# A change to a kernel

A Trainium2 kernel in raw Bass. Each change is traced through the code before it is run; then its result is given, and at the end why.

## The inputs

The reference program's inputs, by name, type and shape:

~~~text
x: float32 [4, 256, 256]
itok_BxS_13_99985: int32 [4, 256]
ctx_2048: float32 [4, 256, 256]
itok_BxS_0_1023: int32 [4, 256]
mask_BxSx4224_bf0: bool [4, 256, 528]
L0_ffn_gate_w: float32 [256, 768]
L0_ffn_up_w: float32 [256, 768]
L0_ffn_down_w: float32 [768, 256]
L0_ffn_gate_scale: float32 [768]
L0_ffn_up_scale: float32 [768]
L0_ffn_down_scale: float32 [256]
L1_ffn_w1: float32 [704, 256]
L1_ffn_w2: float32 [256, 704]
L1_ffn_w3: float32 [704, 256]
L2_xattn_wq: float32 [256, 256]
L2_xattn_wk: float32 [256, 256]
L2_xattn_wv: float32 [256, 256]
L2_xattn_wo: float32 [256, 256]
L2_ffn_gate_w: float32 [1024, 256]
L2_ffn_gate_b: float32 [1024]
L2_ffn_val_w: float32 [1024, 256]
L2_ffn_val_b: float32 [1024]
L2_ffn_out_w: float32 [256, 1024]
L2_ffn_out_b: float32 [256]
L3_xattn_W_kvc: float32 [256, 64]
L3_xattn_W_dq: float32 [256, 96]
L3_xattn_W_uq: float32 [96, 2048]
L3_xattn_W_qr: float32 [96, 1024]
L3_xattn_W_uk: float32 [64, 2048]
L3_xattn_W_kr: float32 [64, 64]
L3_xattn_W_uv: float32 [64, 2048]
L3_xattn_W_o: float32 [2048, 256]
L3_ffn_gate_w: float32 [256, 64]
L3_ffn_gate_proj_w: float32 [64, 256, 96]
L3_ffn_up_proj_w: float32 [64, 256, 96]
L3_ffn_down_proj_w: float32 [64, 96, 256]
~~~

## The kernel

This version passes the check below. Parts that the changes do not touch are left out, as marked.

~~~python
from contextlib import ExitStack
import numpy as np
import concourse.bass as bass
from concourse import mybir
F32 = mybir.dt.float32
F32R = mybir.dt.float32r
BF16 = mybir.dt.bfloat16
F16 = mybir.dt.float16
FP8 = mybir.dt.float8e4
I32 = mybir.dt.int32
U32 = mybir.dt.uint32
ALU = mybir.AluOpType
# ... lines 13 to 16 left out
D = 256
# ... lines 18 to 23 left out
CAP = 192
FIRST, LAST = 4, 62
# ... lines 26 to 42 left out
        self.sem, self.base = sem, base
    def at(self, n):
        return self.sem, self.base + n
# ... lines 46 to 60 left out
        self.nc, self.at = nc, at
# ... lines 62 to 73 left out
NW, NX, NY, AHEAD = 12, 6, 8, 1
def memory(nc, ctx, m):
    m.B = [ctx.enter_context(nc.psum_tensor(f"bank{i}", [P, 512], F32)) for i in range(8)]
# ... lines 77 to 83 left out
    m.ident, m.ones, m.before = [a(n, [P, P]) for n in ("ident", "ones", "before")]
# ... lines 85 to 180 left out
    a.at = al.at
# ... lines 182 to 253 left out
    m.sg7 = [a(f"sg7{i}", [96, 512]) for i in range(3)]
    m.h7 = [a(f"h7{i}", [96, 512]) for i in range(3)]
    m.h7h, m.h7l = [[a(f"h7{n}{i}", [96, 512], F32R) for i in range(3)] for n in "hl"]
    assert a.at == rest + NW * 5120 + 12 * 2048
    m.xe7 = a("xe7", [P, NX, 3, ROW])
    m.x7h, m.x7l = [[a(f"x7{n}{i}", [P, 2, 2 * CAP], F32R) for i in range(3)] for n in "hl"]
# ... lines 260 to 298 left out
def mm3(T, out, lh, ll, rh, rl, first, last, **kw):
    T.matmul(out, lh, rh, start=first, stop=False, **kw)
    T.matmul(out, lh, rl, start=False, stop=False, **kw)
    return T.matmul(out, ll, rh, start=False, stop=last, **kw)
# ... lines 303 to 307 left out
class Norm:
# ... lines 309 to 317 left out
        V, m = self.nc.vector, self.m
# ... lines 319 to 323 left out
        V, m = self.nc.vector, self.m
# ... lines 325 to 328 left out
        G, m = self.nc.gpsimd, self.m
# ... lines 330 to 333 left out
        V, m = self.nc.vector, self.m
# ... lines 335 to 341 left out
        G, m = self.nc.gpsimd, self.m
# ... lines 343 to 347 left out
        A, m = self.nc.scalar, self.m
# ... lines 349 to 353 left out
        G, m = self.nc.gpsimd, self.m
# ... lines 355 to 362 left out
    def tensor_turn(self, g):
        T, m = self.nc.tensor, self.m
        T.wait_ge(*self.applied(g))
        if g >= 2:
            T.wait_ge(*self.htl.at(g - 1))
        for c in range(2):
            for j in range(2):
                i = T.transpose(m.B[g % 2][:, c * 256 + j * 128:c * 256 + j * 128 + 128],
                                m.HN[:, 2 * g + j, c * 128:c * 128 + 128], m.ident[:])
        i.then_inc(self.tr.sem, 1)
    def scalar_high(self, g):
        A, m = self.nc.scalar, self.m
# ... lines 375 to 377 left out
    def vector_low(self, g):
        V, m = self.nc.vector, self.m
        w = slice(256 * g, 256 * g + 256)
        V.wait_ge(*self.hth.at(g + 1))
        V.tensor_tensor(m.HTl[:, :, w], m.B[g % 2][:].rearrange("p (c n) -> p c n", c=2),
                        m.HTh[:, :, w].bitcast(F32), ALU.subtract).then_inc(self.htl.sem, 1)
# ... lines 384 to 391 left out
def begin(nc, io, m, sig):
# ... lines 393 to 400 left out
        S = nc.sync
# ... lines 402 to 420 left out
    def gpsimd():
        G, c = nc.gpsimd, m.const
        G.memset(m.ident[:], 0.0).then_inc(c.sem, 1)
        G.wait_ge(*c.at(1))
        G.affine_select(out=m.ident[:], in_=m.ident[:], compare_op=ALU.not_equal, fill=1.0, base=0,
                        pattern=[[-1, P]], channel_multiplier=1).then_inc(c.sem, 1)
# ... lines 427 to 433 left out
        G.affine_select(out=m.before[:], in_=m.ones[:], compare_op=ALU.is_ge, fill=0.0, base=-1,
                        pattern=[[1, P]], channel_multiplier=-1).then_inc(c.sem, 1)
# ... lines 436 to 440 left out
        G.tensor_copy(m.identb[:], m.ident[:]).then_inc(c.sem, 1)
        G.wait_ge(*c.at(14))
    return {"sync": sync, "gpsimd": gpsimd}
def l0x(nc, io, m, sig):
    T, V, A, G, B = nc.tensor, nc.vector, nc.scalar, nc.gpsimd, m.B
# ... lines 446 to 449 left out
    up, gate, hid, hidh, hidl, down = [sig(n, c) for n, c in (
# ... lines 451 to 488 left out
    def tensor_up(n):
        T.wait_ge(*norm.htl.at(2 * n + 2))
        T.wait_ge(*m.ctl.at(1))
        for f in range(2):
# ... lines 493 to 496 left out
            i.then_inc(up.sem, 1)
    def few_bank(e):
        return B[2 + e // 2][:, e % 2 * 256:e % 2 * 256 + 256].rearrange("p (f n) -> p f n", f=2)
    def tensor_up_few(part):
        if part == 0:
            T.wait_ge(*rowl.at(1))
            T.wait_ge(*hid.at(2))
# ... lines 504 to 521 left out
    def tensor_down(n):
        T.wait_ge(*hidl.at(2 * n + 2))
        if n == 0:
            T.wait_ge(*norm.htl.at(4))
        for j in range(2):
            b = 4 * n + j
            for i2 in range(2):
                q = (2 * j + i2) * 128
                for f in range(2):
                    i = mm3(T, B[b][:, i2 * 256:i2 * 256 + 256], m.u0h[n][:, f, q:q + 128], m.u0l[n][:, f, q:q + 128],
                            m.CTh[:, 3, f, :], m.CTl[:, 3, f, :], f == 0, f == 1)
            i.then_inc(down.sem, 1)
# ... lines 534 to 573 left out
    def scalar_gate(n):
        for f in range(2):
            A.wait_ge(*up.at(2 * n + f + 1))
            if n:
                A.wait_ge(*hid.at(f + 1))
            A.activation(m.sl[f][:], B[2 + 2 * n + f][:], ACT.Silu).then_inc(gate.sem, 1)
    def scalar_high(n):
        for f in range(2):
            A.wait_ge(*hid.at(2 * n + f + 1))
# ... lines 583 to 587 left out
    def scalar_gate_few(part):
        A.wait_ge(*upc.at(part + 1))
        A.activation(m.slc[:, part_of(part)], few_banks(part), ACT.Silu).then_inc(gatec.sem, 1)
# ... lines 591 to 658 left out
    def vector_hidden(n):
        for f in range(2):
            V.wait_ge(*gate.at(2 * n + f + 1))
            V.tensor_tensor(m.u0[n][:, f, :], B[2 + 2 * n + f][:], m.sl[f][:], ALU.mult).then_inc(hid.sem, 1)
# ... lines 663 to 769 left out
def l0x_wide(nc, io, m, sig):
    T, V, A, G, B = nc.tensor, nc.vector, nc.scalar, nc.gpsimd, m.B
# ... lines 772 to 775 left out
    up, gate, hid, hidh, hidl, down = [sig(n, 16) for n in ("up", "gate", "hid", "hid_hi", "hid_lo", "down")]
# ... lines 777 to 781 left out
    def tensor_up(k):
# ... lines 783 to 787 left out
        for f in range(2):
# ... lines 789 to 792 left out
            i.then_inc(up.sem, 1)
    def tensor_down(k):
        n, e = divmod(k, 4)
        T.wait_ge(*hidl.at(2 * k + 2))
        for j in range(2):
            b = (0, 1, 6, 7)[(2 * k + j) % 4]
            if k == 0:
                T.wait_ge(*norm.htl.at(3 + j))
            if k == 6:
                T.wait_ge(*nxt.htl.at(1 + j))
            for i2 in range(2):
                q = (2 * j + i2) * 128
                for f in range(2):
                    i = mm3(T, B[b][:, i2 * 256:i2 * 256 + 256], m.u0h[k % 2][:, f, q:q + 128],
                            m.u0l[k % 2][:, f, q:q + 128], m.CTh[:, e, f, :], m.CTl[:, e, f, :], f == 0, f == 1)
            i.then_inc(down.sem, 1)
# ... lines 809 to 825 left out
    def scalar():
# ... lines 827 to 833 left out
        for k in range(8):
            for f in range(2):
                A.wait_ge(*up.at(2 * k + f + 1))
                A.activation(m.sl[f][:], B[bank(k, f)][:], ACT.Silu).then_inc(gate.sem, 1)
                A.wait_ge(*hid.at(2 * k + f + 1))
# ... lines 839 to 879 left out
    def vector():
# ... lines 881 to 895 left out
        for k in range(9):
# ... lines 897 to 907 left out
            if k < 8:
                for f in range(2):
                    V.wait_ge(*gate.at(2 * k + f + 1))
                    V.tensor_tensor(m.u0[k % 2][:, f, :], B[bank(k, f)][:], m.sl[f][:],
                                    ALU.mult).then_inc(hid.sem, 1)
# ... lines 913 to 939 left out
def l0f(nc, io, m, sig):
    T, V, A, G, S, B = nc.tensor, nc.vector, nc.scalar, nc.gpsimd, nc.sync, m.B
# ... lines 942 to 947 left out
    up, gate, hid, hidh, hidl = [sig(n, 12) for n in ("up", "gate", "hid", "hid_hi", "hid_lo")]
# ... lines 949 to 952 left out
    before = m.l0x_over
# ... lines 954 to 968 left out
    def tensor_up(k):
# ... lines 970 to 975 left out
        if k >= 2:
            T.wait_ge(*hid.at(k - 1))
        c6 = slice(i6 * 128, i6 * 128 + 128)
        w = slice(n * 512, n * 512 + 512)
        for bank, wt in ((bg, gwv), (bu, uwv)):
# ... lines 981 to 984 left out
        i.then_inc(up.sem, 1)
    def tensor_down(q):
        n, f = divmod(q, 6)
        T.wait_ge(*hidl.at(q + 1))
        if q == 0:
            T.wait_ge(*norm.htl.at(4))
        if q == 6:
            T.wait_ge(*scaled.at(4))
        for i in range(4):
            c = slice(i * 128, i * 128 + 128)
            T.matmul(B[down_bank[i]][:, 0:256], m.hh[:, q % 4, c], dwv[:, f, :], start=(f == 0), stop=False)
            r = T.matmul(B[down_bank[i]][:, 0:256], m.hl[:, q % 4, c], dwv[:, f, :], start=False, stop=(f == 5))
            if f == 5:
                r.then_inc(down.sem, 1)
        if f < 5:
            r.then_inc(part.sem, 1)
# ... lines 1001 to 1012 left out
    def scalar():
        A.wait_ge(*m.ld_scale.at(48))
        A.wait_ge(*m.ld_ctx.at(16))
        for k in range(12):
            A.wait_ge(*up.at(k + 1))
            A.activation(m.sg0[k % 2][:], B[2 + 2 * (k % 2)][:], ACT.Silu,
                         scale=m.gs[:, k % 6:k % 6 + 1]).then_inc(gate.sem, 1)
# ... lines 1020 to 1023 left out
            A.wait_ge(*hid.at(k + 1))
# ... lines 1025 to 1032 left out
    def vector():
        V.wait_ge(*m.ld_scale.at(48))
        for k in range(12):
# ... lines 1036 to 1039 left out
            V.wait_ge(*gate.at(k + 1))
            if k >= 3:
                V.wait_ge(*hidl.at(k - 2))
            V.scalar_tensor_tensor(m.hf[k % 3][:], B[3 + 2 * (k % 2)][:], m.us[:, k % 6:k % 6 + 1],
                                   m.sg0[k % 2][:], ALU.mult, ALU.mult).then_inc(hid.sem, 1)
# ... lines 1045 to 1082 left out
def l1x(nc, io, m, sig):
    T, V, A, G, S, B = nc.tensor, nc.vector, nc.scalar, nc.gpsimd, nc.sync, m.B
    norm, prev = m.next_norm, m.xfinal
# ... lines 1086 to 1099 left out
    def sync():
        S.wait_ge(*prev(NT - 1))
# ... lines 1102 to 1106 left out
        for s in range(2):
            half = slice(64 * s, 64 * s + 64)
            S.dma_start(m.cosa[half, :], io["cosa"][half, s, :]).then_inc(m.tabld.sem, 16)
# ... lines 1110 to 1177 left out
    def tensor_turn(k):
        t, heads = pair(k)
        for i in heads:
            T.wait_ge(*ex.at(2 * k + i % 2 + 1))
            if k >= 1:
                T.wait_ge(*pt.at(2 * k + i % 2 - 1))
            for nn in range(2):
                for mc in range(2):
                    ins = T.transpose(B[4 + i % 2][:, nn * 256 + mc * 128:nn * 256 + mc * 128 + 128],
                                      m.p2[2 * (k % 3) + i % 2][:, mc, nn * 128:nn * 128 + 128], m.ident[:])
            ins.then_inc(tr.sem, 1)
# ... lines 1189 to 1337 left out
def bitffn(nc, io, m, sig, f, hid, names, kidx, missing, bias, beside):
    T, V, A, G, S, B = nc.tensor, nc.vector, nc.scalar, nc.gpsimd, nc.sync, m.B
    nh, nk = hid // 2, (hid + 127) // 128
    norm, prev = m.next_norm, m.xfinal
# ... lines 1342 to 1348 left out
    xq, xt, xqt, dm = [sig(n, NT) for n in ("x_quant", "x_quant_T", "x_quant_T_sbuf", "down")]
    hmx, hmc, hrc, dh, hq, ht, hqt = [sig(n, NT) for n in (
        "h_max", "h_clip", "h_recip", "h_scale", "h_quant", "h_quant_T", "h_quant_T_sbuf")]
    up, gate, hd = [sig(n, 2 * NT) for n in ("up", "gate", "hid_p" if bias else "hid")]
# ... lines 1353 to 1355 left out
    def sync():
        S.wait_ge(*prev(NT - 1))
        beside["sync"]()
    def tensor_up(t, halves=(0, 1)):
# ... lines 1360 to 1364 left out
        for c2 in halves:
# ... lines 1366 to 1375 left out
            r.then_inc(up.sem, 1)
    def tensor_turn_x(t):
# ... lines 1378 to 1388 left out
        xl = low_half(f.xf[t % 3][:], D)
        for c in range(2):
            i = T.transpose(pb[:, c * 128:c * 128 + 128], xl[:, c * 128:c * 128 + 128], m.identb[:])
        i.then_inc(xt.sem, 1)
# ... lines 1393 to 1401 left out
    def tensor_down(t):
        T.wait_ge(*hqt.at(t + 1))
        if t == 0 and bias:
            T.wait_ge(*m.latents_read)
        if t:
            T.wait_ge(*x.at(t))
        for c in range(nk):
            k = min(128, hid - 128 * c)
            i = T.matmul(B[7][:, 0:D], f.hqt[t % 2][0:k, c, :], wd[0:k, c, :], start=(c == 0), stop=(c == nk - 1))
        i.then_inc(dm.sem, 1)
# ... lines 1412 to 1429 left out
    def scalar_gate(t):
        if t % 2 == 0:
            A.wait_ge(*dg.at(t // 2 + 1))
        for c2 in range(2):
            A.wait_ge(*up.at(2 * t + c2 + 1))
            A.activation(f.sg[c2][:], B[2 + 2 * c2][:, 0:nh], ACT.Silu, scale=f.dg[:, t:t + 1]).then_inc(gate.sem, 1)
    def scalar_turned_x(t):
        A.wait_ge(*xt.at(t + 1))
# ... lines 1438 to 1450 left out
    def scalar_round_x(t):
        A.wait_ge(*rc.at(t // 2 + 1))
        if t >= 3:
            A.wait_ge(*xt.at(t - 2))
# ... lines 1455 to 1484 left out
    def vector_up(t):
# ... lines 1486 to 1489 left out
        for c2 in range(2):
            w = slice(c2 * nh, c2 * nh + nh)
            V.wait_ge(*gate.at(2 * t + c2 + 1))
# ... lines 1493 to 1578 left out
def l2x(nc, io, m, sig):
    T, V, A, G, S, B = nc.tensor, nc.vector, nc.scalar, nc.gpsimd, nc.sync, m.B
    norm, prev = m.next_norm, m.xfinal
# ... lines 1582 to 1644 left out
    def tensor_turn(k):
        b = 2 + k % 2
        T.wait_ge(*ex.at(k + 1))
        if k >= 2:
            T.wait_ge(*ptl.at(k - 1))
        else:
            T.wait_ge(*pjl.at(9 + k))
        for c in range(4):
            i = T.transpose(B[b][:, c * 128:c * 128 + 128], m.p4[k % 2][:, c * 128:c * 128 + 128], m.ident[:])
        i.then_inc(tr.sem, 1)
    def tensor_out(g):
# ... lines 1656 to 1659 left out
        for dc in range(2):
            d = slice(dc * 128, dc * 128 + 128)
            for c in range(4):
                vh = m.CNh[:, 2 * g + c, d] if c < 2 else m.vnh[:, 2 * g + c - 2, d]
                vl = m.CNl[:, 2 * g + c, d] if c < 2 else m.vnl[:, 2 * g + c - 2, d]
                i = mm3(T, B[b][:, dc * 256:dc * 256 + 256], vh, vl, m.pt4h[g % 2][:, c, :], m.pt4l[g % 2][:, c, :],
                        c == 0, c == 3)
        i.then_inc(pv.sem, 1)
    def tensor_y(g):
        b = 6 + g % 2
        T.wait_ge(*ol.at(g + 1))
        for j in range(2):
            for dc in range(2):
                i = mm3(T, B[b][:, j * 256:j * 256 + 256], m.ot4h[g % 2][:, dc, j * 128:j * 128 + 128],
# ... lines 1674 to 1696 left out
    def scalar():
# ... lines 1698 to 1704 left out
        for k in range(NT + 3):
# ... lines 1706 to 1709 left out
            if 1 <= k < NT + 1:
                q = k - 1
                g, j = divmod(q, 2)
# ... lines 1713 to 1729 left out
    def vector():
        ffn = m.ahead[1024]
        norm.vector_rest(prev)
        for i, src, hi, lo in projected():
            if i == 2:
                norm.vector_low(3)
            V.wait_ge(*pjh.at(i + 1))
            V.tensor_tensor(lo, src, hi.bitcast(F32), ALU.subtract).then_inc(pjl.sem, 1)
        for k in range(NT + 3):
# ... lines 1739 to 1748 left out
            if 1 <= k < NT + 1:
                q = k - 1
                g, j = divmod(q, 2)
# ... lines 1752 to 1773 left out
    def sync():
        S.wait_ge(*prev(NT - 1))
# ... lines 1776 to 1787 left out
    A, G = nc.scalar, nc.gpsimd
# ... lines 1789 to 1807 left out
        V, m, seg = self.nc.vector, self.m, self.seg
# ... lines 1809 to 1815 left out
def keys(nc, io, m, sig):
    T, V, A, G, S, B = nc.tensor, nc.vector, nc.scalar, nc.gpsimd, nc.sync, m.B
# ... lines 1818 to 1840 left out
    def tensor(k):
        if k == 3:
            T.wait_ge(*m.w6l.at(1))
            for c in range(2):
                i = mm3(T, B[1][:], m.kvch[:, c, :], m.kvcl[:, c, :], m.CTh[:, :, c, near], m.CTl[:, :, c, near],
# ... lines 1846 to 1853 left out
        if k == 9:
            T.wait_ge(*turned.at(2))
            for t in range(4):
                i = T.transpose(B[1][:, t * 64:t * 64 + 64], m.KL[low, t * NEAR:t * NEAR + NEAR], m.ident[low, low])
# ... lines 1858 to 1909 left out
def keys_wide(nc, io, m, sig):
    T, V, A, G, S, B = nc.tensor, nc.vector, nc.scalar, nc.gpsimd, nc.sync, m.B
# ... lines 1912 to 1927 left out
    def half(n):
# ... lines 1929 to 1945 left out
    def tensor(k):
        for n in range(2 if k == 3 else 0):
            if n == 0:
                T.wait_ge(*m.w6l.at(1))
            for c in range(2):
                i = mm3(T, B[lat_bank[n]][:], m.kvch[:, c, :], m.kvcl[:, c, :], m.CTh[:, 2 * n:2 * n + 2, c, :],
                        m.CTl[:, 2 * n:2 * n + 2, c, :], c == 0, c == 1)
            i.then_inc(lat.sem, 1)
        if 5 <= k < 9:
            n, j = divmod(k - 5, 2)
# ... lines 1956 to 1960 left out
            mm3(T, B[1][:], m.krh[:, j, :], m.krl[:, j, :], m.KBh[low, half(n)], m.KBl[low, half(n)],
# ... lines 1962 to 1978 left out
    def scalar(k):
# ... lines 1980 to 1988 left out
        for n in range(2 if k == 4 else 0):
            A.wait_ge(*lat.at(n + 1))
            for hi, _, r in latents:
                A.copy(hi[r, half(n)], B[lat_bank[n]][r, :]).then_inc(kvh.sem, 1)
        if k in (8, 10):
            n = k // 2 - 4
            A.wait_ge(*added.at(n + 1))
            for hi, _, r in turning:
                A.copy(hi[r, half(n)], m.tk[2 * n][r, :]).then_inc(roph.sem, 1)
    def vector(k):
        if k == 3:
            seg.vector()
        for n in range(2 if k == 5 else 0):
            V.wait_ge(*kvh.at(2 * n + 2))
            for hi, lo, r in latents:
                V.tensor_tensor(lo[r, half(n)], B[lat_bank[n]][r, :], hi[r, half(n)].bitcast(F32), ALU.subtract).then_inc(kvl.sem, 1)
        if 6 <= k < 10:
            n, j = divmod(k - 6, 2)
# ... lines 2007 to 2014 left out
        if k in (9, 11):
            n = (k - 9) // 2
            V.wait_ge(*roph.at(2 * n + 2))
            for hi, lo, r in turning:
                V.tensor_tensor(lo[r, half(n)], m.tk[2 * n][r, :], hi[r, half(n)].bitcast(F32),
# ... lines 2020 to 2024 left out
    def gpsimd(k):
        if k == 4:
            G.tensor_copy(m.identr[:], m.ident[0:64, 0:64]).then_inc(unit.sem, 1)
# ... lines 2028 to 2037 left out
def l3p(nc, io, m, sig):
    T, V, A, G, B = nc.tensor, nc.vector, nc.scalar, nc.gpsimd, m.B
    norm, prev = m.next_norm, m.xfinal
# ... lines 2041 to 2048 left out
    def absorbed(half, s):
        src = B[2 + half][0:96, :].rearrange("p (a b m) -> p a b m", b=2, m=64)[:, :, s, :]
        r, c = slice(4 * half, 4 * half + 4), slice(64 * s, 64 * s + 64)
        return src, by2h[:, r, 1, c], by2l[:, r, 1, c]
    def tensor_absorb(half):
        for q in range(8):
            hd = 8 * half + q
            i = T.matmul(B[2 + half][0:96, q * 64:q * 64 + 64], m.uq[:, hd, :], m.uk[:, hd, :], start=True, stop=True)
# ... lines 2057 to 2069 left out
    def tensor_compress(n):
        w = slice(n * 512, n * 512 + 512)
        T.wait_ge(*norm.htl.at(2 * n + 2))
        for c in range(2):
            i = mm3(T, B[6 + n][0:96, :], m.dqh[:, c, :], m.dql[:, c, :], m.HTh[:, c, w], m.HTl[:, c, w],
# ... lines 2075 to 2093 left out
    def scalar():
        A.copy(by2h[:, :, 0, :], qr2).then_inc(qrh.sem, 1)
        for half in range(2):
            A.wait_ge(*ab.at(half + 1))
            for s in range(2):
                src, hi, _ = absorbed(half, s)
# ... lines 2100 to 2112 left out
    def vector_absorbed(half):
        for s in range(2):
            src, hi, lo = absorbed(half, s)
            V.wait_ge(*abh.at(2 * half + 2))
            V.tensor_tensor(lo, src, hi.bitcast(F32), ALU.subtract).then_inc(abl.sem, 1)
    def vector():
        norm.vector_stats(7, prev(7))
# ... lines 2120 to 2124 left out
        norm.vector_low(2)
        norm.vector_low(3)
# ... lines 2127 to 2136 left out
def l3p_wide(nc, io, m, sig):
    T, V, A, G, B = nc.tensor, nc.vector, nc.scalar, nc.gpsimd, m.B
    norm, prev = m.next_norm, m.xfinal
# ... lines 2140 to 2148 left out
    def absorbed(half, s):
        src = B[2 + half][0:96, :].rearrange("p (a b m) -> p a b m", b=2, m=64)[:, :, s, :]
        r, c = slice(4 * half, 4 * half + 4), slice(64 * s, 64 * s + 64)
        return src, by2h[:, r, 1, c], by2l[:, r, 1, c]
    def tensor_absorb(half):
        for q in range(8):
            hd = 8 * half + q
            i = T.matmul(B[2 + half][0:96, q * 64:q * 64 + 64], m.uq[:, hd, :], m.uk[:, hd, :], start=True, stop=True)
# ... lines 2157 to 2169 left out
    def tensor_compress(n):
        w = slice(n * 512, n * 512 + 512)
        T.wait_ge(*norm.htl.at(2 * n + 2))
        for c in range(2):
            i = mm3(T, B[6 + n][0:96, :], m.dqh[:, c, :], m.dql[:, c, :], m.HTh[:, c, w], m.HTl[:, c, w],
# ... lines 2175 to 2192 left out
    def scalar():
        A.copy(by2h[:, :, 0, :], qr2).then_inc(qrh.sem, 1)
        for half in range(2):
            A.wait_ge(*ab.at(half + 1))
            for s in range(2):
                src, hi, _ = absorbed(half, s)
# ... lines 2199 to 2216 left out
    def vector_absorbed(half):
        for s in range(2):
            src, hi, lo = absorbed(half, s)
            V.wait_ge(*abh.at(2 * half + 2))
            V.tensor_tensor(lo, src, hi.bitcast(F32), ALU.subtract).then_inc(abl.sem, 1)
    def vector():
        norm.vector_stats(7, prev(7))
# ... lines 2224 to 2228 left out
        norm.vector_low(2)
        norm.vector_low(3)
# ... lines 2231 to 2235 left out
        m.first_query["vector_low"]()
# ... lines 2237 to 2245 left out
def l3x(nc, io, m, sig):
    T, V, A, G, B = nc.tensor, nc.vector, nc.scalar, nc.gpsimd, m.B
# ... lines 2248 to 2250 left out
    m.next_norm = Norm(nc, m, sig, rows=m.row7[:, :, 0:D])
    r, w7 = m.router, m.weights = Router(nc, io, m, sig), Weights(nc, io, m, sig)
    done = m.xfinal
    bank = B[5]
# ... lines 2255 to 2267 left out
    def sync():
        S = nc.sync
# ... lines 2270 to 2273 left out
        for i in range(8):
            S.dma_start(m.buf_out[1024 * i:1024 * i + 1024, :].rearrange("(p r) n -> p r n", r=8),
                        m.zt[:, 0:D].unsqueeze(1).to_broadcast([P, 8, D])).then_inc(m.cleared.sem, 16)
    def tensor_query(k):
        g, p = divmod(k, 8)
# ... lines 2279 to 2286 left out
        mm3(T, B[0][:, 0:256], m.QWh[:, 2 * p, :], m.QWl[:, 2 * p, :], m.qch[:, w], m.qcl[:, w], True, True)
        mm3(T, B[0][:, 256:512], m.QSh[:, c], m.QSl[:, c], m.qch[:, w], m.qcl[:, w], True, True).then_inc(qp.sem, 1)
        if k:
            T.wait_ge(*qlh.at(k))
        mm3(T, B[1][:, 0:256], m.QWh[:, 2 * p + 1, :], m.QWl[:, 2 * p + 1, :], m.qch[:, w], m.qcl[:, w], True,
# ... lines 2292 to 2308 left out
    def tensor_turn(k):
        T.wait_ge(*(pn.at(k + 1) if k < OWN else pnv.at(k + 1 - OWN)))
        if k >= 1:
            T.wait_ge(*pt.at(k))
        for i in range(4):
            r = T.transpose(B[4][:, i * 128:i * 128 + 128], m.p6n[k % 5][:, i, :], m.ident[:])
        r.then_inc(tr.sem, 1)
# ... lines 2316 to 2325 left out
    def tensor_y(k):
        g, p = divmod(k, 8)
# ... lines 2328 to 2410 left out
    def vector():
        for k in range(74):
# ... lines 2413 to 2428 left out
            if k >= 26:
# ... lines 2430 to 2442 left out
                if ago == 15:
                    r.vector_low(g)
# ... lines 2445 to 2453 left out
    def gpsimd():
        r.gpsimd_small()
        for k in range(74):
# ... lines 2457 to 2467 left out
            if k >= 26:
# ... lines 2469 to 2473 left out
                elif g:
                    r.gpsimd_scatters(g - 1, ago + 3)
    return {"tensor": tensor, "scalar": scalar, "vector": vector, "gpsimd": gpsimd, "sync": sync}
def l3x_wide(nc, io, m, sig):
    T, V, A, G, B = nc.tensor, nc.vector, nc.scalar, nc.gpsimd, m.B
# ... lines 2479 to 2481 left out
    m.next_norm = Norm(nc, m, sig, rows=m.row7[:, :, 0:D])
    r, w7 = m.router, m.weights = Router(nc, io, m, sig), Weights(nc, io, m, sig)
    done = m.xfinal
    bank = B[0]
# ... lines 2486 to 2498 left out
    def sync():
        S = nc.sync
# ... lines 2501 to 2504 left out
        for i in range(8):
            S.dma_start(m.buf_out[1024 * i:1024 * i + 1024, :].rearrange("(p r) n -> p r n", r=8),
                        m.zt[:, 0:D].unsqueeze(1).to_broadcast([P, 8, D])).then_inc(m.cleared.sem, 16)
    def tensor_query(k):
        g, p = divmod(k, 8)
# ... lines 2510 to 2525 left out
        mm3(T, B[0][:, 0:256], m.QWh[:, 2 * p, :], m.QWl[:, 2 * p, :], m.qch[:, w], m.qcl[:, w], True, True)
        mm3(T, B[0][:, 256:512], m.QSh[:, c], m.QSl[:, c], m.qch[:, w], m.qcl[:, w], True, True).then_inc(qp.sem, 1)
        if k:
            T.wait_ge(*qll.at(k))
        mm3(T, B[1][:, 0:256], m.QWh[:, 2 * p + 1, :], m.QWl[:, 2 * p + 1, :], m.qch[:, w], m.qcl[:, w], True,
# ... lines 2531 to 2552 left out
    def tensor_turn(k2):
        b, j = 4 + k2 % 2, k2 % 5
        T.wait_ge(*pn.at(k2 + 1))
        if k2 >= 2:
            T.wait_ge(*pt.at(k2 - 1))
        for s in range(2):
            for c in range(2):
                i = T.transpose(B[b][:, s * 256 + c * 128:s * 256 + c * 128 + 128],
                                m.p6[j][:, s, c * 128:c * 128 + 128], m.ident[:])
        i.then_inc(tr.sem, 1)
# ... lines 2563 to 2574 left out
    def tensor_y(k):
        g, p = divmod(k, 8)
# ... lines 2577 to 2579 left out
        for q in range(2):
            c = slice(q * 128, q * 128 + 128)
            i = mm3(T, B[7][:, q * 256:q * 256 + 256], m.op6h[k % 2][:, c], m.op6l[k % 2][:, c], m.Bwh[:, p, :],
# ... lines 2583 to 2656 left out
    m.first_query = {"tensor": lambda: tensor_query(0), "scalar": lambda: scalar_query(0),
                     "vector": lambda: vector_query(0), "vector_low": lambda: vector_query_low(0)}
# ... lines 2659 to 2666 left out
    def vector():
        for k in range(74):
# ... lines 2669 to 2694 left out
            if k >= 26:
# ... lines 2696 to 2706 left out
                if ago == 13:
                    r.vector_low(g)
# ... lines 2709 to 2715 left out
    def gpsimd():
        r.gpsimd_small()
        for k in range(74):
# ... lines 2719 to 2729 left out
            if k >= 26:
# ... lines 2731 to 2735 left out
                elif g and ago < 11:
                    r.gpsimd_scatters(g - 1, ago + 5)
    return {"tensor": tensor, "scalar": scalar, "vector": vector, "gpsimd": gpsimd, "sync": sync}
class Weights:
# ... lines 2740 to 2755 left out
        S, m = self.nc.sync, self.m
# ... lines 2757 to 2760 left out
        A, m = self.nc.scalar, self.m
        A.wait_ge(*self.ld[e % 8].at(16 * (e // 8 + 1)))
        A.copy(self.high(e)[:], self.whole(e)).then_inc(self.hi.sem, 1)
    def vector_low(self, e):
        V = self.nc.vector
        V.wait_ge(*self.hi.at(e + 1))
        V.tensor_tensor(self.low(e)[:], self.whole(e), self.high(e)[:].bitcast(F32),
                        ALU.subtract).then_inc(self.lo_v.sem, 1)
    def gpsimd_low(self, e):
        G = self.nc.gpsimd
# ... lines 2771 to 2773 left out
class Router:
# ... lines 2775 to 2789 left out
        S, m = self.nc.sync, self.m
# ... lines 2791 to 2793 left out
        G, m = self.nc.gpsimd, self.m
        G.tensor_copy(m.oneb[:], m.ones[:]).then_inc(self.small.sem, 1)
        G.tensor_copy(m.beforeb[:], m.before[:]).then_inc(self.small.sem, 1)
    def gpsimd_places(self):
        G, m, c = self.nc.gpsimd, self.m, self.places
        G.tensor_copy(m.row7[:, :, BASE:ROW], m.place[:].unsqueeze(2).to_broadcast([P, NT, ROW - BASE])).then_inc(
            c.sem, 1)
        G.iota(m.my7i[:], pattern=[[2 * CAP, (LAST - FIRST) // 2], [P, 3]], base=expert(FIRST) * CAP + 1,
# ... lines 2802 to 2810 left out
    def tensor_turn(self, g, bank):
        T, m = self.nc.tensor, self.m
        T.wait_ge(*self.norm.hn.at(2 * g + 2))
        for c in range(2):
            for j in range(2):
                i = T.transpose(bank[:, c * 256 + j * 128:c * 256 + j * 128 + 128],
                                m.row7[:, 2 * g + j, c * 128:c * 128 + 128], m.ident[:])
        i.then_inc(self.norm.tr.sem, 1)
    def scalar_turned(self, g, bank):
        A, m = self.nc.scalar, self.m
# ... lines 2821 to 2824 left out
        A, m = self.nc.scalar, self.m
# ... lines 2826 to 2828 left out
    def vector_low(self, g):
        V, m = self.nc.vector, self.m
        w = slice(256 * g, 256 * g + 256)
        V.wait_ge(*self.norm.hth.at(g + 1))
        V.tensor_tensor(m.HTl[:, :, w], m.hT32[:, :, w], m.HTh[:, :, w].bitcast(F32), ALU.subtract).then_inc(
            self.norm.htl.sem, 1)
    def tensor_logits(self, g, bank):
        T, m = self.nc.tensor, self.m
# ... lines 2837 to 2846 left out
        V, m, p = self.nc.vector, self.m, slice(2 * g, 2 * g + 2)
# ... lines 2848 to 2860 left out
        T, m = self.nc.tensor, self.m
# ... lines 2862 to 2873 left out
        T, m = self.nc.tensor, self.m
# ... lines 2875 to 2882 left out
        V, m, p = self.nc.vector, self.m, slice(2 * g, 2 * g + 2)
# ... lines 2884 to 2892 left out
        V, m, c = self.nc.vector, self.m, self.si
# ... lines 2894 to 2907 left out
        G, m = self.nc.gpsimd, self.m
# ... lines 2909 to 2918 left out
        G.indirect_dma_start(out=m.buf_in, out_offset=bass.IndirectOffsetOnAxis(ap=m.si7[:, t, j:j + 1], axis=0),
                             in_=m.row7[:, t, :], in_offset=None).then_inc(m.scattered.sem, 16)
# ... lines 2921 to 2924 left out
        A, m = self.nc.scalar, self.m
# ... lines 2926 to 2929 left out
        V, m = self.nc.vector, self.m
# ... lines 2931 to 2940 left out
        V, m = self.nc.vector, self.m
# ... lines 2942 to 2951 left out
        V, m, p = self.nc.vector, self.m, slice(2 * g, 2 * g + 2)
# ... lines 2953 to 2959 left out
    def vector_fit(self, bank):
        V, m = self.nc.vector, self.m
# ... lines 2962 to 2964 left out
        V.tensor_scalar(m.fit7[:], m.top7[:], float(CAP), None, ALU.is_le).then_inc(m.fit.sem, 1)
class Dense:
    def __init__(self, nc, m, sig, runs, others=0):
        self.nc, self.m = nc, m
        self.up, self.gate, self.hid, self.hidh, self.hidl = [sig(n, runs + others) for n in (
            "up", "gate", "hid", "hid_hi", "hid_lo")]
# ... lines 2971 to 2975 left out
    def tensor_up(self, i, e, n, part, at=None):
        T, m = self.nc.tensor, self.m
# ... lines 2978 to 2980 left out
        wh, wl = m.weights.high(e), m.weights.low(e)
        for c in range(2):
            col = slice(192 * part + 96 * c, 192 * part + 96 * c + 96)
            r = mm3(T, m.B[self.up_banks(i)[part]][0:96, :], wh[:, col], wl[:, col], m.HTh[:, c, w], m.HTl[:, c, w],
                    c == 0, c == 1)
        if part:
            r.then_inc(self.up.sem, 1)
# ... lines 2988 to 2990 left out
    def scalar_gate(self, i, at):
        A, m, n = self.nc.scalar, self.m, i % 2
        A.wait_ge(*self.up.at(at + 1))
        A.activation(m.sg7[n][:], m.B[self.up_banks(i)[0]][0:96, :], ACT.Silu).then_inc(self.gate.sem, 1)
    def scalar_high(self, i, at):
        A, m, n = self.nc.scalar, self.m, i % 2
        A.wait_ge(*self.hid.at(at + 1))
        A.copy(m.h7h[n][:], m.h7[n][:]).then_inc(self.hidh.sem, 1)
    def vector(self, i, at):
        self.vector_hidden(i, at)
        self.vector_low(i, at)
    def vector_hidden(self, i, at):
        V, m, n = self.nc.vector, self.m, i % 2
        V.wait_ge(*self.gate.at(at + 1))
        V.tensor_tensor(m.h7[n][:], m.B[self.up_banks(i)[1]][0:96, :], m.sg7[n][:], ALU.mult).then_inc(self.hid.sem, 1)
    def vector_low(self, i, at):
        V, m, n = self.nc.vector, self.m, i % 2
        V.wait_ge(*self.hidh.at(at + 1))
        V.tensor_tensor(m.h7l[n][:], m.h7[n][:], m.h7h[n][:].bitcast(F32), ALU.subtract).then_inc(self.hidl.sem, 1)
    def tensor_down(self, i, e, at, bank_free):
        T, m, n = self.nc.tensor, self.m, i % 2
        wh, wl = m.weights.high(e), m.weights.low(e)
        T.wait_ge(*self.hidl.at(at + 1))
        for j in range(2):
            if bank_free[j]:
                T.wait_ge(*bank_free[j])
            for i2 in range(2):
                c = slice((2 * j + i2) * 128, (2 * j + i2) * 128 + 128)
                r = mm3(T, m.B[self.down_bank(i, j)][:, i2 * 256:i2 * 256 + 256], m.h7h[n][:, c], m.h7l[n][:, c],
                        wh[0:96, 384:640], wl[0:96, 384:640], True, True)
            r.then_inc(self.down.sem, 1)
    def vector_add(self, i, e, n, downs, x, before):
        V, m = self.nc.vector, self.m
# ... lines 3024 to 3031 left out
def head(nc, io, m, sig):
    T, V, A, G, S, B = nc.tensor, nc.vector, nc.scalar, nc.gpsimd, nc.sync, m.B
    r, w7, prev, norm = m.router, m.weights, m.xfinal, m.next_norm
# ... lines 3035 to 3038 left out
    bank = B[6]
# ... lines 3040 to 3091 left out
    def vector():
        r.vector_stats(3, prev)
        r.norm.vector_apply(3)
        for i in range(nd + 1):
# ... lines 3096 to 3099 left out
            if i < nd:
                dense.vector_low(i, i)
# ... lines 3102 to 3106 left out
            if i == 2:
                r.vector_own(7)
                r.vector_row_weights(7)
                r.vector_low(3)
# ... lines 3111 to 3119 left out
            if 3 <= i < 3 + LOWS:
                w7.vector_low(FIRST + i - 3)
    def pace(n):
        k = n // 2 - 3
        if m.slots_used and n % 2 == 0 and k >= 0:
            if k < 2 or k % 2:
                G.wait_ge(*dense.up.at(min(nd, k + 1 if k < 2 else (k + 3) // 2)))
# ... lines 3127 to 3135 left out
def few(nc, io, m, sig):
    T, V, A, G, S, B = nc.tensor, nc.vector, nc.scalar, nc.gpsimd, nc.sync, m.B
    w7, prev, last = m.weights, m.x, m.xlast
    ns, nl = LAST - FIRST, 2 * (E7 - LAST)
    batches, chunks = -(-ns // 4), 3 * ns // 2
    gap = sig("zero_columns", 6)
    dense = Dense(nc, m, sig, nl, ns)
    up, gate, hid, hidh, hidl, down = dense.up, dense.gate, dense.hid, dense.hidh, dense.hidl, dense.down
    xld = [sig(f"load{8 + s}" if s < 4 else f"ld_rows{s}", 16 * -(-ns // (2 * NX))) for s in range(NX)]
    xt, xh, xl, ye = [sig(n, c) for n, c in (
        ("normed_T", ns), ("normed_T_hi", ns), ("normed_T_lo", ns), ("rows_out_sbuf", chunks))]
# ... lines 3147 to 3158 left out
    def rows(buf, e):
        return buf[e * CAP:e * CAP + 2 * CAP, :].rearrange("(p r) n -> p r n", r=3)
    def part(s):
        n = s % 6
        return n // 2, (slice(0, CAP), slice(512 - CAP, 512))[n % 2]
    def rows_load(j):
        if j >= NX:
            S.wait_ge(*xt.at(2 * (j - NX) + 2))
            S.wait_ge(*meta.at(5 * ((j - NX) // 2) + 5))
        S.dma_start(m.xe7[:, j % NX], rows(m.buf_in, expert(FIRST + 2 * j))).then_inc(xld[j % NX].sem, 16)
    def sync():
# ... lines 3170 to 3172 left out
        for k in range(ns + 2):
            if k % 2 == 0 and k // 2 + AHEAD < ns // 2:
# ... lines 3175 to 3179 left out
        for n in (3, 2, 1, 0):
            if n == 3:
                S.wait_ge(*xt.at(ns))
                S.wait_ge(*meta.at(5 * batches))
            if n == 2:
                S.wait_ge(*up.at(ns))
            if n == 1:
                S.wait_ge(*down.at(ns))
            landed(chunks - 1 - 3 * n)
            S.dma_start(m.rw7[n][:], m.buf_out[2048 * n:2048 * n + 2048, :].rearrange(
                "(p t j) n -> p t j n", t=NT, j=2)).then_inc(rld[n].sem, 16)
        S.wait_ge(*xg.at(2))
        S.dma_start(io["out"][:, by_gpsimd, :], m.X[:, by_gpsimd, :]).then_inc(out.sem, 16)
        S.wait_ge(*x.at(4 * nl + 2))
        S.dma_start(io["out"][:, 4:6, :], m.X[:, 4:6, :]).then_inc(out.sem, 16)
        S.wait_ge(*xs.at(1))
        S.dma_start(io["out"][:, by_tensor, :], m.X[:, by_tensor, :]).then_inc(out.sem, 16)
        S.wait_ge(*x.at(4 * nl + 3))
        S.dma_start(io["out"][:, 6:8, :], m.X[:, 6:8, :]).then_inc(out.sem, 16)
        S.wait_ge(*out.at(16 * 4))
    def tensor_turn(s):
        j, c = divmod(s, 2)
        T.wait_ge(*xld[j % NX].at(16 * (j // NX + 1)))
        if s >= 2:
            T.wait_ge(*xl.at(s - 1))
# ... lines 3205 to 3234 stand in the diff
            d = mm3(T, out_bank(q + i), m.h7h[n][:, c], m.h7l[n][:, c], wh[0:96, 384:640], wl[0:96, 384:640],
# ... lines 3236 to 3246 stand in the diff
                tensor_turn(k - 3)
        for k in range(nl + 1):
            if k < nl:
                for half in range(2):
                    dense.tensor_up(k, LAST + k // 2, k % 2, half)
            if k >= 1:
                q = k - 1
                g = [2 * q + j - 3 for j in range(2)]
                dense.tensor_down(q, LAST + q // 2, ns + q, [
                    x.at(2 * b + 2) if b >= 0 else ye.at(chunks) for b in g])
        for n in (3, 2, 1):
            tensor_sum(n)
        T.wait_ge(*dense_done(1))
        T.matmul(B[6][:], m.ident[:], m.X[:, by_tensor, :], start=False, stop=False)
        tensor_sum(0)
    def tensor_sum(n):
        T.wait_ge(*rld[n].at(16))
        if n == 3:
            T.wait_ge(*ye.at(chunks))
        for j in range(2):
            i = T.matmul(B[6][:], m.ident[:], m.rw7[n][:, by_tensor, j, :], start=(n == 3 and j == 0),
                         stop=(n == 0 and j == 1))
        if n == 0:
            i.then_inc(summed.sem, 1)
# ... lines 3271 to 3277 stand in the diff
        A.copy(m.x7h[j % 3][:, c, :], B[c][:, 0:2 * CAP]).then_inc(xh.sem, 1)
    def scalar_out(s):
        j = s // 2
        A.wait_ge(*down.at(s + 1))
        if s % 2 == 0:
            A.wait_ge(*meta.at(5 * (j // 2) + 4))
        for q in (3 * j,) if s % 2 == 0 else (3 * j + 1, 3 * j + 2):
            if q >= NY:
                A.wait_ge(*ysc[q % NY].at(16 * (q // NY)))
            A.activation(m.ye7[q % NY][:], out_bank(q), ACT.Copy, scale=m.wd7[:, 0, q:q + 1]).then_inc(ye.sem, 1)
    def scalar_hidden(s):
        n, w = part(s)
# ... lines 3290 to 3304 stand in the diff
        for k in range(nl):
            dense.scalar(k, ns + k)
        A.wait_ge(*summed.at(1))
        A.copy(m.X[:, by_tensor, :], B[6][:].rearrange("p (t n) -> p t n", t=2)).then_inc(xs.sem, 1)
    def vector_turn(s):
        j, c = divmod(s, 2)
        V.wait_ge(*xh.at(s + 1))
        V.tensor_tensor(m.x7l[j % 3][:, c, :], B[c][:, 0:2 * CAP], m.x7h[j % 3][:, c, :].bitcast(F32),
                        ALU.subtract).then_inc(xl.sem, 1)
    def vector_low(s):
        n, w = part(s)
        V.wait_ge(*hidh.at(s + 1))
        V.tensor_tensor(m.h7l[n][:, w], m.h7[n][:, w], m.h7h[n][:, w].bitcast(F32), ALU.subtract).then_inc(hidl.sem, 1)
    def vector_meta(n):
        b, step = divmod(n, 4)
        n = min(2, ns // 2 - 2 * b)
        at = slice(2 * b % NX, 2 * b % NX + n)
        q = slice(6 * b, 6 * b + 3 * n)
        o = m.own7[b % 2][:, 0:3 * n, :]
        v = m.pick7[b % 2][:, :, 0:3 * n, :]
        if step == 0:
            V.wait_ge(*xt.at(4 * b + 2 * n))
            V.tensor_tensor(o, m.xe7[:, at, :, S8:W8].rearrange("p e r j -> p (e r) j"),
                            m.my7[:, 2 * b:2 * b + n, :].rearrange("p e r -> p (e r)").unsqueeze(2).to_broadcast(
                                [P, 3 * n, 8]), ALU.is_equal).then_inc(meta.sem, 1)
        if step == 1:
            V.wait_ge(*meta.at(5 * b + 1))
            V.tensor_tensor(v[:, 0], o, m.xe7[:, at, :, W8:BASE].rearrange("p e r j -> p (e r) j"),
                            ALU.mult).then_inc(meta.sem, 1)
            V.tensor_tensor(v[:, 1], o, m.rank7[:].unsqueeze(1).to_broadcast([P, 3 * n, 8]),
                            ALU.mult).then_inc(meta.sem, 1)
        if step == 2:
            V.wait_ge(*meta.at(5 * b + 3))
            V.reduce_sum(m.wd7[:, :, q], v, AX.X).then_inc(meta.sem, 1)
        if step == 3:
            V.wait_ge(*meta.at(5 * b + 4))
            V.tensor_tensor(m.di7[:, q], m.wd7[:, 1, q], m.xe7[:, at, :, BASE].rearrange("p e r -> p (e r)"),
                            ALU.add).then_inc(meta.sem, 1)
# ... lines 3343 to 3349 stand in the diff
        V.wait_ge(*rld[n].at(16))
        V.tensor_tensor(r[:, by_vector, 0, :], r[:, by_vector, 0, :], r[:, by_vector, 1, :],
                        ALU.add).then_inc(red.sem, 1)
        if n in (1, 2):
            V.wait_ge(*red.at(6 - 2 * n))
            V.tensor_tensor(had[:, by_vector, 0, :], had[:, by_vector, 0, :], r[:, by_vector, 0, :],
# ... lines 3356 to 3373 stand in the diff
            if k >= 1:
                q = k - 1
                dense.vector_add(q, LAST + q // 2, q % 2, ns + 2 * q, x, lambda t: 4 * (q - 2) + t % 4 + 1 if q >= 2 else 0)
            if k >= 2:
                vector_sum(nl + 1 - k)
        V.wait_ge(*red.at(5))
        V.wait_ge(*dense_done(7))
        V.tensor_tensor(m.X[:, by_vector, :], m.X[:, by_vector, :], m.rw7[3][:, by_vector, 0, :],
# ... lines 3382 to 3387 left out
    def gpsimd():
        G.wait_ge(*prev.at(8 * FIRST))
        for n in range(3):
            for to in (m.h7h[n], m.h7l[n]):
                G.memset(to[:, CAP:512 - CAP].bitcast(F32), 0.0).then_inc(gap.sem, 1)
        G.wait_ge(*m.cleared.at(16 * 8))
        for q in range(chunks):
            if q % 6 == 0:
                G.wait_ge(*meta.at(5 * (q // 6) + 5))
# ... lines 3397 to 3405 stand in the diff
                oob_is_err=False).then_inc(ysc[q % NY].sem, 16)
        for n in (3, 2, 1):
            gpsimd_sum(n)
        G.wait_ge(*redg.at(5))
        G.wait_ge(*dense_done(3))
        G.tensor_tensor(m.X[:, by_gpsimd, :], m.X[:, by_gpsimd, :], m.rw7[3][:, by_gpsimd, 0, :],
                        ALU.add).then_inc(xg.sem, 1)
# ... lines 3413 to 3427 left out
def every(nc, io, m, sig):
    T, V, A, G, S = nc.tensor, nc.vector, nc.scalar, nc.gpsimd, nc.sync
    w7, prev, last = m.weights, m.x, m.xlast
# ... lines 3431 to 3455 left out
    def vector():
        V.wait_ge(*prev.at(8 * FIRST))
        for e in range(FIRST + LOWS, FIRST + 8):
            w7.vector_low(e)
        for k in range(runs + 1):
            if k < runs:
                dense.vector(k, k)
            if k % 2 and FIRST + 8 + k // 2 < E7:
                w7.vector_low(FIRST + 8 + k // 2)
# ... lines 3465 to 3477 left out
    for engine in (nc.scalar, nc.gpsimd, nc.tensor, nc.sync, nc.vector):
# ... lines 3479 to 3503 left out
        S = nc.sync
# ... lines 3505 to 3524 left out
    for engine in ("sync", "gpsimd", "tensor", "scalar", "vector"):
# ... lines 3526 to 3528 left out
def tables():
    half = 32
    inv = (1.0 / (np.float32(10000.0) ** (np.arange(half, dtype=np.float32) / np.float32(half)))).astype(np.float32)
# ... lines 3532 to 3539 left out
def layouts(i):
# ... lines 3541 to 3545 left out
    z["x"] = a["x"].reshape(NT, P, D).transpose(1, 0, 2)
    c = a["ctx_2048"]
    z["ctx"] = c.reshape(NT, P, D).transpose(1, 0, 2)
    z["ctxT"] = c.transpose(2, 0, 1).reshape(2, P, 4, D).transpose(1, 2, 0, 3)
# ... lines 3550 to 3557 left out
    z["w2"] = rows(np.concatenate([a["L1_ffn_w2"].T, np.zeros((64, D), np.float32)], 0))
# ... lines 3559 to 3574 left out
    z["w6_o"] = a["L3_xattn_W_o"].reshape(16, P, D).transpose(1, 0, 2)
    z["rg"] = a["L3_ffn_gate_w"].reshape(2, P, 64).transpose(1, 0, 2)
    gp = a["L3_ffn_gate_proj_w"].reshape(64, 2, P, 96).transpose(0, 2, 1, 3).reshape(64, P, 192)
    up = a["L3_ffn_up_proj_w"].reshape(64, 2, P, 96).transpose(0, 2, 1, 3).reshape(64, P, 192)
    dn = np.concatenate([a["L3_ffn_down_proj_w"], np.zeros((64, 32, D), np.float32)], 1)
    z["w7"] = np.concatenate([gp, up, dn], 2)
    z["base"] = np.tile(np.arange(E7, dtype=np.float32) * CAP + 1, 2)[None]
# ... lines 3582 to 3584 left out
def kernel(**inputs):
# ... lines 3586 to 3592 left out
    io["out"] = nc.dram_tensor("out_0", (P, NT, D), F32, kind="ExternalOutput").ap()
# ... lines 3594 to 3596 left out
    return o.transpose(1, 0, 2).reshape(4, 256, D)
~~~

## The check

Each version is built for the chip and then run in the instruction-level simulator with its race detector on. The run must end, and the outputs must be finite and agree with the reference within bounds. A version can fail by a data race, a semaphore race, a deadlock, NaN or inf, wrong values, a read of memory that it has not written, or a refusal by the build. The simulator fills memory that was never written with NaN and refuses most reads of bytes that still belong to an earlier tile. The race detector takes semaphore waits and drains, with what follows from them, as order. Queue order serves between TensorE's matmuls and transposes, except in the row-tile case below; on another engine it does not order a compute instruction's write after an earlier compute instruction's read, whatever the distance. It also counts as data races, when nothing orders them, two engines on one PSUM bank and 32-partition quadrant, reads included; two matmuls from different row tiles of one tiling mode into one bank and quadrant; and two Pool instructions in which different Q7 cores both read or both write the same 16 partitions, the cores being counted from each operand's start partition. A wait on an engine's compute instruction covers its earlier compute instructions. Most reads of SBUF or PSUM bytes last written under another tensor's name are refused, padding included.

## Change 1, to the kernel above

~~~diff
--- before.py
+++ after.py
@@ -3205,30 +3205,34 @@
         for r in range(3):
             i = T.transpose(B[c][:, r * 128:r * 128 + 128], m.xe7[:, j % NX, r, c * 128:c * 128 + 128], m.ident[:])
         i.then_inc(xt.sem, 1)
+    def up_bank(s):
+        return B[(2, 3, 6)[s % 3]][0:96, :]
     def tensor_up(s):
         e, j, own = FIRST + s, s // 2, slice(s % 2 * CAP, s % 2 * CAP + CAP)
         wh, wl = w7.high(e), w7.low(e)
         T.wait_ge(*w7.low_done(e))
         T.wait_ge(*xl.at(2 * j + 2))
-        if s >= 2:
-            T.wait_ge(*hid.at(s - 1))
+        if s >= 3:
+            T.wait_ge(*hid.at(s - 2))
         for o in range(2):
             for c in range(2):
                 col = slice(192 * o + 96 * c, 192 * o + 96 * c + 96)
-                r = mm3(T, B[2 + s % 2][0:96, o * CAP:o * CAP + CAP], wh[:, col], wl[:, col],
+                r = mm3(T, up_bank(s)[:, o * CAP:o * CAP + CAP], wh[:, col], wl[:, col],
                         m.x7h[j % 3][:, c, own], m.x7l[j % 3][:, c, own], c == 0, c == 1)
         r.then_inc(up.sem, 1)
     def out_bank(q):
-        return B[4 + q % 4][:, 0:D]
+        j, i = divmod(q, 3)
+        half = i == 2
+        return B[(4, 5, 7)[(2 * j + (i > 0)) % 3]][:, half * D:half * D + D]
     def tensor_down(s):
         e, q = FIRST + s, 3 * (s // 2) + s % 2
         wh, wl = w7.high(e), w7.low(e)
         n, w = part(s)
         T.wait_ge(*hidl.at(s + 1))
-        if s >= 2:
+        if s == 0:
+            T.wait_ge(*gap.at(6))
+        elif s % 2 == 0:
             T.wait_ge(*ye.at(q - 2))
-        else:
-            T.wait_ge(*gap.at(6))
         for i in range(2):
             c = slice(s % 2 * 256 + i * 128, s % 2 * 256 + i * 128 + 128)
             shared = s % 2 != i
@@ -3236,11 +3240,11 @@
                     not shared or i == 1, not shared or i == 0, skip_group_check=True)
         d.then_inc(down.sem, 1)
     def tensor():
-        for k in range(ns + 11):
+        for k in range(ns + 12):
             if 7 <= k < ns + 7:
                 tensor_up(k - 7)
-            if k >= 11:
-                tensor_down(k - 11)
+            if k >= 12:
+                tensor_down(k - 12)
             if k == 5:
                 beat(T, m, B[2][:, 0:128], 6)
             if 3 <= k < ns + 3:
@@ -3271,7 +3275,7 @@
     def scalar_gate(s):
         n, w = part(s)
         A.wait_ge(*up.at(s + 1))
-        A.activation(m.sg7[s % 3][:, 0:CAP], B[2 + s % 2][0:96, 0:CAP], ACT.Silu).then_inc(gate.sem, 1)
+        A.activation(m.sg7[s % 3][:, 0:CAP], up_bank(s)[:, 0:CAP], ACT.Silu).then_inc(gate.sem, 1)
     def scalar_turn(s):
         j, c = divmod(s, 2)
         A.wait_ge(*xt.at(s + 1))
@@ -3290,15 +3294,15 @@
         A.wait_ge(*hid.at(s + 1))
         A.copy(m.h7h[n][:, w], m.h7[n][:, w]).then_inc(hidh.sem, 1)
     def scalar():
-        for k in range(ns + 12):
-            if 8 <= k < ns + 8:
-                scalar_gate(k - 8)
+        for k in range(ns + 13):
+            if 9 <= k < ns + 9:
+                scalar_gate(k - 9)
             if 4 <= k < ns + 4:
                 scalar_turn(k - 4)
-            if k >= 12:
-                scalar_out(k - 12)
-            if 9 <= k < ns + 9:
-                scalar_hidden(k - 9)
+            if k >= 13:
+                scalar_out(k - 13)
+            if 10 <= k < ns + 10:
+                scalar_hidden(k - 10)
             e = FIRST + k - 4
             if FIRST + 8 <= e < E7:
                 w7.scalar_high(e)
@@ -3343,7 +3347,7 @@
     def vector_gated(s):
         n, w = part(s)
         V.wait_ge(*gate.at(s + 1))
-        V.tensor_tensor(m.h7[n][:, w], B[2 + s % 2][0:96, CAP:2 * CAP], m.sg7[s % 3][:, 0:CAP],
+        V.tensor_tensor(m.h7[n][:, w], up_bank(s)[:, CAP:2 * CAP], m.sg7[s % 3][:, 0:CAP],
                         ALU.mult).then_inc(hid.sem, 1)
     def vector_sum(n):
         r, had = m.rw7[n], m.rw7[3]
@@ -3356,18 +3360,18 @@
                             ALU.add).then_inc(red.sem, 1)
     def vector():
         V.wait_ge(*prev.at(8 * FIRST))
-        for k in range(ns + 10):
+        for k in range(ns + 11):
             if 5 <= k < ns + 5:
                 vector_turn(k - 5)
-            if k >= 10:
-                vector_low(k - 10)
+            if k >= 11:
+                vector_low(k - 11)
             if 7 <= k < 7 + 4 * batches:
                 vector_meta(k - 7)
             e = FIRST + k - 5
             if FIRST + LOWS <= e < E7:
                 w7.vector_low(e)
-            if 8 <= k < ns + 8:
-                vector_gated(k - 8)
+            if 9 <= k < ns + 9:
+                vector_gated(k - 9)
         for k in range(nl + 1):
             if k < nl:
                 dense.vector(k, ns + k)
@@ -3397,9 +3401,9 @@
             G.wait_ge(*ye.at(q + 1))
             j, i = divmod(q, 3)
             if i == 1:
-                G.wait_ge(*up.at(min(ns, 2 * j + 7)))
+                G.wait_ge(*up.at(min(ns, 2 * j + 8)))
             else:
-                G.wait_ge(*xt.at(min(ns, 2 * j + (10 if i == 0 else 11))))
+                G.wait_ge(*xt.at(min(ns, 2 * j + (11 if i == 0 else 12))))
             G.indirect_dma_start(
                 out=m.buf_out, out_offset=bass.IndirectOffsetOnAxis(ap=m.di7[:, q:q + 1], axis=0),
                 in_=m.ye7[q % NY][:], in_offset=None, bounds_check=NONE - 1,
~~~

### Trace

1. Hunks in order.
- Tensor up: new `up_bank(s)` rotates B[2], B[3], B[6]; the wait becomes `hid.at(s - 2)` from s = 3.
- `out_bank(q)`: banks 4, 5, 7, with the third chunk of a pair in columns 256:512.
- `tensor_down`: gap wait only at s = 0, `ye.at(q - 2)` only for even s.
- Tensor loop: down moves from k-11 to k-12.
- Scalar: gate reads `up_bank`; gate k-9, out k-13, hidden k-10; turn stays at k-4.
- Vector: gated reads `up_bank` and runs at k-9, low at k-11; turn and meta stay.
- GpSimd: pacing waits on `up` and `xt` rise by one.

2. Up banks. Up(s) for s = 0, 1, 2, 3 uses B[2], B[3], B[6], B[2]. Up(3) waits hid 1, so vector_gated(0) has read B[2]. That multiply waited `gate.at(1)`, so scalar_gate(0) has read it as well. Up(30) waits hid 28, which is gated(27), the same bank. Up(57) waits hid 55, gated(54), the same bank. The rotation length and the wait distance agree. Scalar and vector reads of one bank are ordered by the gate wait.

3. Is B[6] free at up(2)? `head` has `bank = B[6]`, and up(2) waits on no hid. It does wait `xl.at(2 * j + 2)` = xl 4. vector_turn(3) gives that after `xh.at(4)`, so both engines that can read PSUM have finished their earlier instructions, the head's included. `beat` at k = 5 uses B[2] on TensorE itself, before up(0) at k = 7. B[6] is free.

4. Out banks by pair j: pair 0 uses 4 | 5, 5; pair 1 uses 7 | 4, 4; pair 2 uses 5 | 7, 7; pair 3 uses 4 | 5, 5. The slices are 0:256 or 256:512, 1 KiB each, inside one 2 KiB bank. `half` is a bool, and `half * D` is the integer 0 or 256.

5. Reuse on even s. Down(2) has q = 3 and waits ye 1: chunk 0 has been read from B[4]. It writes B[7] and B[4]. Down(4) has q = 6 and waits ye 4: chunks 0 to 3 are out, so B[5] (chunks 1, 2) and B[7] (chunk 3) are free. Down(6) waits ye 7: chunks 4, 5 left B[4] and chunk 6 left B[5]. In general the first bank needs ye 3j-3, the second ye 3j-2, and the wait gives 3j-2. At j = 28 it is ye 82, with need 82.

6. Odd s lost its ye wait. Down(2j+1) writes chunks 3j+1 and 3j+2, both in the bank that down(2j) already claimed. Meanwhile scalar_out(2j) reads chunk 3j, in the other bank of the pair: for j = 0, B[4] read against B[5] written. scalar_out(2j+1) reads B[5] for j = 0 while down(2) writes B[7], B[4]; down(3) writes B[4]. Down(4) needs B[5] and has ye 4. No two engines meet in one bank. The lost gap wait at s = 1 is inherited from s = 0 on the same queue.

7. Does the start flag in the shared bank destroy a sum? The Trainium skill's PSUM page says a first matmul clears the has_written bits of the whole 2 KiB bank, but not its data. Down(2j), i = 1 opens chunk 3j+1 with start. Down(2j+1), i = 0 adds its three products with start False, and only then i = 1 starts chunk 3j+2 in the other half. Chunk 3j+1 needs no further accumulation. Between the two downs, ups go to 2, 3, 6 and transposes to 0, 1, so the open group's bits survive. The order inside the loop is the right one.

8. x7h has three slots. scalar_turn(2j) overwrites the slot of pair j-3, whose last reader is up(2j-5). The turn runs at k = 2j+4, after scalar_gate(k-9) = gate(2j-5) in the same trip, which waits up 2j-4: exactly up(2j-5) complete. First case: turn(6) at k = 10 follows gate(1), waiting up 2. The margin went from one to zero, but is enough. x7l follows through `xh`. vector_turn's old read of x7h is covered through xl and up.

9. sg7 slot s%3: gate(s) at k = s+9; scalar_hidden(s-3) at k = s+7 waited hid s-2, so gated(s-3) has read it.

10. h7 slots repeat after six s. gated(s) waits gate s+1; the scalar queue has by then passed out(s-6) at k = s+7, which waited down(s-6), which waited hidl. So vector_low(s-6)'s read precedes the vector's new write through semaphores, not queue order. hidden(s) at k = s+10 follows out(s-3), so down(s-6) is finished with h7h. h7l follows through hidh.

11. Weights: the slot layout is left out. With NW = 12, scalar_high for s runs at k = s+4 behind out(s-9), which waited down(s-9), later than the reader down(s-12).

12. Deadlock? Tensor trip k waits on vector trips up to k-1, scalar out at k-1, and for the transpose vector_turn in trip k, which leads to scalar k-1 and tensor k-2. Scalar trip k waits tensor k-1 and k-2 and vector k-1. Vector trip k waits scalar gate in trip k, first on that queue, which needs tensor k-2. No circle closes.

13. GpSimd pacing. For i = 0, xt 2j+11 comes at tensor trip 2j+13; i = 1, up 2j+8 at trip 2j+14; i = 2, xt 2j+12 at trip 2j+14. The ye7 slot is wanted by out at scalar trips 2j+18, 2j+19, 2j+20. These are later, so no loop; `min(ns, ...)` caps the end at 58.

14. Tail. Loops end at down(57) k = 69, out(57) k = 70, low(57) k = 68, gated(57) k = 66: all 58 experts run and ye reaches 87. Dense ups begin after down(57) waited hidl 58, so banks 0 to 3 and 6 have been read by both engines. tensor_sum(3) on B[6] waits `ye.at(chunks)`, and ye leads back through down and hidl to the last gated. Dense's down banks are left out; each first use waits ye 87. dense.scalar_high on h7h[0] follows out(57), which waited down 58.

15. Weighing: no fault was found. The riskiest accesses are the overwrite of x7h with zero margin, closed by gate(2j-5)'s `up.at(s + 1)`, and the odd down without its ye wait, closed by the preceding even `ye.at(q - 2)`. The version should pass.

Verdict before the run: it passes the check (chance of passing: 91 in 100).

### Result

The version passed the check.

## Why change 1 passed

A near version failed with a data race:

~~~text
PsumBankConflict: PSUM bank conflict (core 0): Activation READ(bank4) and the earlier PE WRITE(bank4) both use PSUM bank 4, partitions 0-31, and nothing orders them: the earlier instruction is PE instruction #3031 and engine Activation is only synchronized with PE instructions through #3013.
Prior Instruction I-8319 :  PE Matmult out=[dt.float32@bank4_set+256:[[512, 128], [1, 256]]] in=[dt.float32r@w7h5_400_set+384:[[640, 96], [1, 256]], dt.float32r@h7l0_442_set+256:[[512, 96], [1, 128]]] start_tensor_calc=False stop_tensor_calc=True tile_size=(128, 128) tile_position=(0, 0) 
[cut]
~~~

From that version to this one (the hunks that bear on the fault; 8 others are left out):

~~~diff
--- before.py
+++ after.py
@@ -3226,5 +3222,7 @@
         r.then_inc(up.sem, 1)
     def out_bank(q):
-        return B[4 + q % 4 // 2][:, q % 2 * D:q % 2 * D + D]
+        j, i = divmod(q, 3)
+        half = i == 2
+        return B[(4, 5, 7)[(2 * j + (i > 0)) % 3]][:, half * D:half * D + D]
     def tensor_down(s):
         e, q = FIRST + s, 3 * (s // 2) + s % 2
@@ -3232,8 +3230,8 @@
         n, w = part(s)
         T.wait_ge(*hidl.at(s + 1))
-        if s >= 2:
+        if s == 0:
+            T.wait_ge(*gap.at(6))
+        elif s % 2 == 0:
             T.wait_ge(*ye.at(q - 2))
-        else:
-            T.wait_ge(*gap.at(6))
         for i in range(2):
             c = slice(s % 2 * 256 + i * 128, s % 2 * 256 + i * 128 + 128)
~~~

The easiest place to break was the odd `tensor_down`, which no longer waits on `ye`. It writes chunks 3j+1 and 3j+2 while ScalarE may still be reading chunk 3j.

The line that keeps this right is `return B[(4, 5, 7)[(2 * j + (i > 0)) % 3]][:, half * D:half * D + D]`. Chunk 3j gets one bank, and chunks 3j+1 and 3j+2 share another. On reuse, the second bank needs ye 3j-2, exactly the even wait `T.wait_ge(*ye.at(q - 2))`. The first bank needs only ye 3j-3.

The near version had `B[4 + q % 4 // 2]` with halves by `q % 2`, so chunks 0 and 1 shared bank 4. The message shows a PE write at `bank4_set+256` with start False and stop True, using `w7h5` and `h7l0_442_set+256`. That is `tensor_down(1)`, i = 0, completing chunk 1. The Activation read of bank 4 is likely `scalar_out(0)`, which of the downs waits only for `down.at(1)` (its other wait, `meta.at(4)`, covers no down); the message does not name that call.

Different columns do not help. The deciding rule is bank × 32-partition quadrant, as the message reports and the Trainium skill's PSUM page states. That page has ScalarE reads against TensorE writes at disjoint columns colliding on trn2.

The shared accumulation also holds: chunk 3j+1 finishes before the other half is started.

The trace in hindsight. The forecast was right. Steps 4 to 6 decided it: they list the bank pairs 4 | 5, 7 | 4, 5 | 7, recount the `ye` need as 3j-2 for the second bank, and place the read of chunk 3j in a different bank from the odd down's writes. Step 7 closes the shared-bank flags in the code's order.

Step 11 rested on the left-out weight slot layout, and step 14 on the left-out dense banks. Steps 3 to 6 check only bank 6, not banks 4, 5 and 7, against earlier use by `head`. The pass settles these three for the simulator only.

To carry over. When chunks of matmul output are packed into halves of PSUM banks, check for each write which engine may still be reading the other half, because the conflict goes by bank and 32-partition quadrant and not by columns.
